# A change to a kernel

A Trainium2 kernel in raw Bass. Each change is traced through the code before it is run; then its result is given, and at the end why.

## The inputs

From the reference program:

~~~python
kernel_name = 'mk_macaron_d1_jaxref_r4_7e7b45'
_drawn_inputs = setup_inputs
def setup_inputs(seed: int=0):
    np.random.seed(seed)
    _w = jnp.asarray
    def _L0_attn_setup():
        import jax, jax.numpy as jnp
        import numpy as np
        DT = 0.01
        DAMP_MIN = 0.0005
        BATCH, SEQ, D_IN, N_STATE = (16, 512, 256, 128)
        key = jax.random.key(seed)
        k1, k2, k3, k4, k5 = jax.random.split(key, 5)
        u = jax.random.normal(k1, (BATCH, SEQ, D_IN), jnp.float32)
        A_real = jnp.minimum(jax.random.normal(k2, (N_STATE,), jnp.float32) * 0.1 - DAMP_MIN, -DAMP_MIN)
        A_imag = jax.random.normal(k3, (N_STATE,), jnp.float32)
        B = jax.random.normal(k4, (N_STATE, D_IN), jnp.float32) * 0.02
        C = jax.random.normal(k5, (D_IN, N_STATE), jnp.float32) * 0.02
        return {'u': u, 'A_real': A_real, 'A_imag': A_imag, 'B': B, 'C': C}
    _L0_attn_in = _L0_attn_setup()
    def _L0_ffn_setup():
        import jax, jax.numpy as jnp
        import numpy as np
        B, S, D, E, F = (2, 512, 256, 8, 1024)
        key = jax.random.key(seed)
        ks = jax.random.split(key, 4)
        return {'hidden_states': jax.random.normal(ks[0], (B, S, D), dtype=jnp.float32), 'Wr': jax.random.normal(ks[1], (D, E), dtype=jnp.float32) * (1.0 / np.sqrt(D)), 'W1': jax.random.normal(ks[2], (E, D, F), dtype=jnp.float32) * (1.0 / np.sqrt(D)), 'b1': jnp.zeros((E, F), dtype=jnp.float32), 'W2': jax.random.normal(ks[3], (E, F, D), dtype=jnp.float32) * (1.0 / np.sqrt(F)), 'b2': jnp.zeros((E, D), dtype=jnp.float32)}
    _L0_ffn_in = _L0_ffn_setup()
    _d = {'L0_attn_u': _L0_attn_in['u'], 'L0_attn_A_real': _L0_attn_in['A_real'], 'L0_attn_A_imag': _L0_attn_in['A_imag'], 'L0_attn_B': _L0_attn_in['B'], 'L0_attn_C': _L0_attn_in['C'], 'L0_ffn_Wr': _L0_ffn_in['Wr'], 'L0_ffn_W1': _L0_ffn_in['W1'], 'L0_ffn_b1': _L0_ffn_in['b1'], 'L0_ffn_W2': _L0_ffn_in['W2'], 'L0_ffn_b2': _L0_ffn_in['b2']}
    _x0 = _d['L0_attn_u']
    _d['L0_attn_u'] = jax.random.normal(jax.random.fold_in(jax.random.key(seed), 1), (1, 4096, 256), dtype=_x0.dtype)
    del _x0
    return _d
def setup_inputs(seed=0):
    import zlib
    import numpy as np
    out = dict(_drawn_inputs(seed))
    spreads = {'L0_ffn_b1': (0.0, 0.279), 'L0_ffn_b2': (0.0, 0.1)}
    factors = {}
    for name, (base, spread) in spreads.items():
        noise = np.random.default_rng([zlib.crc32(name.encode()), seed]).standard_normal(out[name].shape)
        drawn = base * np.exp(spread * noise) if base else spread * noise
        out[name] = jnp.asarray(drawn.astype(out[name].dtype))
    for name, factor in factors.items():
        out[name] = (out[name] * factor).astype(out[name].dtype)
    return out
~~~

## The kernel

This version passes the check below. Parts that the changes do not touch are left out, as marked.

~~~python
from contextlib import ExitStack
import concourse.bass as bass
from concourse import mybir
F32 = mybir.dt.float32
F16 = mybir.dt.float16
BF16 = mybir.dt.bfloat16
I32 = mybir.dt.int32
U32 = mybir.dt.uint32
U8 = mybir.dt.uint8
ALU = mybir.AluOpType
ACT = mybir.ActivationFunctionType
AX = mybir.AxisListType.X
ABSMAX = bass.bass_isa.ReduceOp.absmax
P = 128
T = 4096
D = 256
DC = D // P
E = 8
F = 1024
FC = F // P
N = 128
NJ = T // P
CH = 512
CT = CH // P
NC = T // CH
NT = NJ + E - 1
NTE = NT + NT % 2
LATE = 4
XS = 5
GR = 8
RING = 6
# ... lines 32 to 34 left out
SX = 2.0 ** 10
TOP = 2.0 ** 14
HB = float(D)
EXPONENT = 0x7F800000
# ... lines 39 to 45 stand in the diff
        self.engine, self.sem, self.n = engine, sem, 0
    def link(self, instruction):
        instruction.then_inc(self.sem, 1)
        self.n += 1
        self.engine.wait_ge(self.sem, self.n)
def macaron(nc, A):
# ... lines 52 to 56 left out
    with ctx:
        def sb(name, shape, dt=F32):
            return ctx.enter_context(nc.sbuf_tensor(name, shape, dt))
        def sem(name):
            return ctx.enter_context(nc.semaphore(name))
        ARENA = 15872
        big = sb("weights_arena", [P, 2 * E * WB + 4 * ARENA], U8)
# ... lines 64 to 70 stand in the diff
        one = sb("one", [P, 1])
        rev = sb("rev", [P, E])
# ... lines 73 to 79 left out
        b1t = sb("b1t", [P, E * FC])
        ev = sb("ev", [P, 24])
        turn = sb("turn", [P, 2, CH])
        back = sb("back", [P, 2, CH])
# ... lines 84 to 94 stand in the diff
        inv1 = sb("inv1", [P, E])
        inv2 = sb("inv2", [P, E])
        logits = sb("logits", [P, NJ, E])
# ... lines 98 to 101 left out
        eid = sb("eid", [P, NT], I32)
        def view(at, *shape, dt=F32):
            size = 1
            for s in shape:
                size *= s
            words = size // 2 if dt in (F16, BF16) else size
            assert at + words <= ARENA
            a = big[:, 2 * E * WB + 4 * at:2 * E * WB + 4 * (at + words)].bitcast(dt)
            names = "abcd"[:len(shape)]
            if len(shape) == 1:
                return a
            return a.rearrange("p (" + " ".join(names) + ") -> p " + " ".join(names),
                               **{n: s for n, s in zip(names, shape)})
        xall = view(0, NC, CT, D)
        xt = [view(8192 + k * DC * CH, DC, CH) for k in range(2)]
        xstat = view(10240, NJ, 6)
# ... lines 118 to 137 stand in the diff
        xn3 = [view(8192 + k * CT * D, CT, D) for k in range(2)]
        xt3 = view(10240, DC, CH)
        mod = view(11264, 2, CH)
# ... lines 141 to 152 left out
        bank = [ctx.enter_context(nc.psum_tensor(f"bank{k}", [P, 512], F32)) for k in range(8)]
        par_in = sem("par_in")
        xload = [sem(f"xload{c}") for c in range(NC)]
        wload = [sem(f"wload{t}") for t in range(NW)]
        iota_done = sem("iota_done")
# ... lines 158 to 160 left out
        dve_chain = sem("dve_chain")
# ... lines 162 to 164 left out
        a_stats = sem("a_stats")
# ... lines 166 to 171 left out
        a_t = sem("a_t")
        a_xt = sem("a_xt")
        a_lg = sem("a_lg")
        a_ve = sem("a_ve")
        w_sum = sem("w_sum")
# ... lines 177 to 183 stand in the diff
        s_gs = sem("s_gs")
        s_mi = sem("s_mi")
        inv_done = sem("inv_done")
        S = {}
        for ph in (1, 2):
            S[ph] = {k: sem(f"{k}_{ph}") for k in (
                "diff exps top onehot counts rec_ready rec_stored q1 starts pos row rowused sorted_sb b2in xn turned "
                "xt_hi xt m1 gelu h_hi hsplit m2 o_chain o").split()}
            S[ph]["gath"] = [sem(f"gath{k}_{ph}") for k in range(RING)]
            S[ph]["scat"] = [sem(f"scat{k}_{ph}") for k in range(RING)]
        sx = [sem(f"s_load{k}") for k in range(XS)]
        s_store = [sem(f"s_store{k}") for k in range(XS)]
        s_stats, s_un, s_ut, s_uts, s_g, s_in, s_hr, s_y, s_x2, s_st3, s_xn3, s_t3, s_xt3, s_lg, s_lgsb = (
            sem(n) for n in ("s_stats s_un s_ut s_uts s_g s_in s_hr s_y s_x2 s_st3 s_xn3 s_t3 s_xt3 s_lg "
# ... lines 198 to 203 stand in the diff
        def in_slot(k):
            return len(range(k, NT, RING))
        def weight_parts(e, which):
            a = big[:, (2 * e + which) * WB:(2 * e + which + 1) * WB].bitcast(F16)
            if which == 0:
                a = a.rearrange("p (h w) -> p h w", h=2)
            else:
# ... lines 211 to 223 stand in the diff
            def load_x(c):
                sp.dma_start(xall[:, c], u_chunks[c]).then_inc(xload[c], 16)
            load_x(0)
            sp.dma_start(wr[:], A["L0_ffn_Wr"].rearrange("(c p) e -> p c e", p=P)).then_inc(par_in, 16)
            sp.dma_start(araw[:, 0:1], A["L0_attn_A_real"].unsqueeze(1)).then_inc(par_in, 16)
# ... lines 229 to 261 stand in the diff
                sp.dma_start(xs[c], x1_chunks[c]).then_inc(sx[c], 16)
            for c in range(NC):
                sp.wait_ge(s_x2, c + 1)
                sp.dma_start(x2_chunks[c], xs[c % XS]).then_inc(s_store[c % XS], 16)
                new = c - 1 + XS
                if c >= 1 and new < NC:
                    sp.wait_ge(s_store[new % XS], 16 * (new // XS))
                    sp.wait_ge(s_xn3, c)
                    sp.dma_start(xs[new % XS], x1_chunks[new]).then_inc(sx[new % XS], 16)
            store_records(2)
            load_b2(2)
            for k in range(RING):
                sp.wait_ge(S[2]["scat"][k], 16 * in_slot(k))
# ... lines 275 to 281 stand in the diff
            def inv_std(slot, means, to, by, ready, n, done):
                pool.wait_ge(ready, n)
                chain.link(pool.tensor_tensor(to, ve[:, slot, :], mhalf[:, 0:CT], ALU.pow))
                pool.tensor_tensor(by, means, to, ALU.mult).then_inc(done, 1)
            def tile_starts(ph):
                pool.wait_ge(S[ph]["q1"], 1)
                pool.tensor_tensor(sval[:, :, 0, :], q1, tile_start[:].unsqueeze(2).to_broadcast([P, NJ, NTE]), ALU.mult) \
                    .then_inc(S[ph]["starts"], 1)
# ... lines 290 to 353 left out
        def _(act):
            def normalise(src, dst, biases, scales, ready, n, done):
# ... lines 356 to 358 left out
                last.then_inc(done, 1)
            def turned_x(c):
                act.wait_ge(a_t, c + 1)
                if c >= 2:
                    act.wait_ge(a_lg, c - 1)
                for d in range(DC):
# ... lines 365 to 418 stand in the diff
                    act.wait_ge(s["gath"][q % RING], q // RING * 32 + 32)
                    act.activation(xng[q % 2], xg[q % RING], ACT.Identity, bias=recf[:, q % RING, 0:1],
# ... lines 421 to 429 stand in the diff
                        if half == 0 and q >= 2:
                            act.wait_ge(s["hsplit"], q * 2 - 2)
                        for f in range(half * 4, half * 4 + 4):
                            src = bank[2 * (q % 2) + half][:, (f % 4) * P:(f % 4 + 1) * P]
# ... lines 434 to 439 stand in the diff
                if 0 <= c + 1 < NC:
                    act.wait_ge(s_ut, c + 2)
                    if c >= 0:
                        act.wait_ge(s_g, c + 1)
                    for d in range(DC):
                        last = act.copy(uts[:, d, :], bank[d][:])
                    last.then_inc(s_uts, 1)
# ... lines 447 to 472 left out
        @block.vector
        def _(dve):
# ... lines 475 to 481 stand in the diff
            dve.tensor_scalar(earlier[:], iota_r[:], part[:], None, ALU.is_gt)
            dve.memset(ones[:], 1.0)
            dve.memset(one[:], 1.0)
# ... lines 485 to 488 left out
            def row_stats(src, k, means, done):
# ... lines 490 to 496 left out
                dve.tensor_scalar(ve[:, k, :], mv[:, k, :, 1], EPS, None, ALU.add).then_inc(done, 1)
            def entry_stats(c):
                dve.wait_ge(xload[c], 16)
                for i in range(CT):
                    last = dve.bn_stats(xstat[:, c * CT + i, :], xall[:, c, i, :])
                last.then_inc(a_stats, 1)
                dve.wait_ge(a_stats, c + 1)
                for i in range(CT):
                    last = dve.bn_aggr(xmv[:, c * CT + i, :], xstat[:, c * CT + i, :])
# ... lines 506 to 530 stand in the diff
            entry_stats(2)
            col = lambda k: ev[:, k:k + 1]
# ... lines 533 to 552 left out
            def double(n):
                c0, s0 = turn[:, 0, 0:n], turn[:, 1, 0:n]
                cn, sn = turn[:, 0, n - 1:n], turn[:, 1, n - 1:n]
                dve.tensor_scalar(back[:, 0, 0:n], s0, sn, None, ALU.mult)
                link(dve.tensor_scalar(back[:, 1, 0:n], c0, sn, None, ALU.mult))
                dve.scalar_tensor_tensor(turn[:, 0, n:2 * n], c0, cn, back[:, 0, 0:n], ALU.mult, ALU.subtract)
                link(dve.scalar_tensor_tensor(turn[:, 1, n:2 * n], s0, cn, back[:, 1, 0:n], ALU.mult, ALU.add))
            def readout(part):
                col_a, col_b, how = (0, 1, ALU.subtract) if part == 0 else (1, 0, ALU.add)
# ... lines 562 to 585 stand in the diff
            over_e = lambda a: a.unsqueeze(2).to_broadcast([P, NJ, E])
            top = rt[5][:, 0:NJ]
# ... lines 588 to 607 left out
            def route_count(ph):
# ... lines 609 to 613 left out
                ends = ej(rt[4])[:, :, NJ - 1]
                dve.tensor_tensor(cnt[:, 1:E], ends[:, 1:E], ends[:, 0:E - 1], ALU.subtract)
# ... lines 616 to 626 stand in the diff
                link(dve.tensor_reduce(pos, swap(rt[2]), AX, ALU.add))
            def route_tiles(ph):
# ... lines 629 to 641 left out
            def route_rows(ph, g):
                for j in range(GR * g, GR * g + GR):
                    last = dve.tensor_scalar(onerow[:, j, :], iota_b[:], slot_f[:, j:j + 1], None, ALU.is_equal)
                last.then_inc(S[ph]["row"], 1)
            def route_owners(ph):
                ntc = view(12288, NT, E)
# ... lines 648 to 655 stand in the diff
                link(dve.tensor_reduce(halfp, je(rt[1]), AX, ALU.add))
                link(dve.reciprocal(halfp, halfp))
                dve.tensor_scalar(halfp, halfp, 0.5, None, ALU.mult).then_inc(s["rec_ready"], 1)
            def route_sorted(ph):
                s = S[ph]
                dve.wait_ge(s["rowused"], NJ // GR)
# ... lines 662 to 668 left out
                dve.tensor_scalar(sorti[:, :, 2], token, BIG, None, ALU.add).then_inc(s["sorted_sb"], 1)
            def ffn(ph):
# ... lines 671 to 776 stand in the diff
                    b = c - LATE
                    dve.wait_ge(s_lg, b + 1)
                    dve.tensor_copy(logits[:, b * CT:(b + 1) * CT, :],
                                    bank[5][:, 0:CT * E].rearrange("p (i e) -> p i e", e=E)).then_inc(s_lgsb, 1)
# ... lines 781 to 827 left out
        def _(pe):
            pe.wait_ge(const_done, 1)
            pe.wait_ge(par_in, 16 * NPAR)
# ... lines 831 to 837 stand in the diff
            def turn_rows(src, banks, done):
                for d in range(DC):
                    for i in range(CT):
                        last = pe.transpose(banks[d][:, i * P:(i + 1) * P], src[:, i, d * P:(d + 1) * P], ident[:])
                last.then_inc(done, 1)
# ... lines 843 to 854 left out
            for c in range(NC):
                if c + 1 < NC:
                    entry_turn(c + 1)
                if c == 0:
# ... lines 859 to 870 stand in the diff
                pe.wait_ge(s["onehot"], 1)
                if ph == 1:
                    pe.wait_ge(par_sb, 1 + DC)
# ... lines 874 to 879 left out
                for g in range(NJ // GR):
# ... lines 881 to 885 left out
                    last.then_inc(s["rowused"], 1)
                pe.wait_ge(s["sorted_sb"], 1)
            def ffn(ph):
                s = S[ph]
                def turn_tile(q):
# ... lines 891 to 896 stand in the diff
                    last.then_inc(s["turned"], 1)
                def weights_of(q):
# ... lines 899 to 904 stand in the diff
                            pe.wait_ge(s["gelu"], q * 2 - 3 + half)
                        blocks = [[big[:, bass.ds(w + 2 * (wpart * WE + d * F + f * P), 2 * P)].bitcast(F16)
# ... lines 907 to 909 left out
                        for f, weights in enumerate(blocks):
                            n = 0
                            for wpart in range(2):
                                for d in range(DC):
                                    for xpart in range(2 - wpart):
                                        last = pe.matmul(acc[:, f * P:(f + 1) * P], weights[wpart * DC + d],
                                                         xts[q % 2][:, xpart, d, :], start=(n == 0), stop=(n == 5))
                                        n += 1
                        last.then_inc(s["m1"], 1)
# ... lines 919 to 925 stand in the diff
                        parts = [[big[:, bass.ds(w + (WB + (2 * f + h) * 2 * D), 2 * D)].bitcast(F16) for h in range(2)] for f in fs]
                        for block_of in parts[0] + parts[1] + parts[2] + parts[3]:
                            pe.lower_ap(block_of)
                        for f, (high, low) in zip(fs, parts):
                            pe.matmul(acc, hs[q % 2][:, 0, f, :], high, start=(f == 0), stop=False)
                            pe.matmul(acc, hs[q % 2][:, 0, f, :], low, start=False, stop=False)
                            last = pe.matmul(acc, hs[q % 2][:, 1, f, :], high, start=False, stop=(f == FC - 1))
                    last.then_inc(s["m2"], 1)
# ... lines 934 to 943 stand in the diff
                        turn_tile(q + 2)
# ... lines 945 to 953 stand in the diff
                    b = c - 1
# ... lines 955 to 957 left out
                    for i in range(CT):
                        last = pe.matmul(bank[6 + i // 2][:, (i % 2) * D:(i % 2 + 1) * D],
                                         hr[b % 2][:, i * P:(i + 1) * P], ct[:], start=True, stop=True)
                    last.then_inc(s_y, 1)
# ... lines 962 to 1000 left out
~~~

## The check

Each version is built for the chip and then run in the instruction-level simulator with its race detector on. The run must end, and the outputs must be finite and agree with the reference within bounds. A version can fail by a data race, a semaphore race, a deadlock, NaN or inf, wrong values, a read of memory that it has not written, or a refusal by the build. The simulator fills memory that was never written with NaN and refuses most reads of bytes that still belong to an earlier tile.

## Change 1, to the kernel above

~~~diff
--- before.py
+++ after.py
@@ -39,7 +39,7 @@
 TINY = 1e-30
 WE = DC * F
 WB = 2 * WE * 2
-LAG = 4
+LAG = 2
 NW = 2 * E
 class Chain:
     def __init__(self, engine, sem):
@@ -64,7 +64,6 @@
         iota_r = sb("iota_r", [P, P])
         part = sb("part", [P, 1])
         part_i = sb("part_i", [P, 1], I32)
-        iota_i = sb("iota_i", [P, P], I32)
         ident = sb("ident", [P, P])
         earlier = sb("earlier", [P, P], BF16)
         ones = sb("ones", [P, P], BF16)
@@ -84,11 +83,19 @@
         rho = sb("rho", [P, 1])
         state = sb("state", [P, 2])
         wsum = sb("wsum", [P, NW])
-        bound = sb("bound", [P, NW + E])
-        wmag = bound[:, 0:NW]
+        bound = sb("bound", [P, E, 3])
         wscale = sb("wscale", [P, NW])
-        gtop = sb("gtop", [P, 1])
-        gall = sb("gall", [P, NW + E])
+        gtop = sb("gtop", [P, E])
+        gbc = sb("gbc", [P, P])
+        gall = sb("gall", [P, E, 3])
+        ginv = sb("ginv", [P, E, 3])
+        key = sb("key", [P, E])
+        ahead = sb("ahead", [P, E, E])
+        ahead_t = sb("ahead_t", [P, E, E])
+        rank = sb("rank", [P, E])
+        rank_step = sb("rank_step", [P, E])
+        order_f = sb("order_f", [P, E])
+        order = sb("order", [P, E], I32)
         xscale = sb("xscale", [P, E])
         hpow = sb("hpow", [P, E])
         hscale = sb("hscale", [P, E])
@@ -118,20 +125,21 @@
         xmv = view(10432, NJ, 2)
         xve = view(10496, NJ)
         xneg = view(10528, NJ)
-        gbc = view(12608, P)
+        iota_i = view(12992, P).bitcast(I32)
         onesf = view(13120, P)
-        dump = view(13312, DC * F, dt=BF16)
         sval = view(8192, NJ, 2, NTE, dt=BF16)
         q1 = view(9472, NJ, NTE, dt=BF16)
         onerow = view(10240, NJ, P, dt=BF16)
         rt = [view(14336 + 256 * k, E * NJ) for k in range(6)]
         hb = [view(k * 1024, FC, P) for k in range(2)]
-        b2b = view(2048, E * D)
-        hs = [view(4096 + k * 1024, 2, FC, P, dt=F16) for k in range(2)]
-        og = [view(6144 + k * D, D) for k in range(2)]
-        xg = [view(8192 + k * D, D) for k in range(RING)]
-        xng = [view(9728 + k * D, D) for k in range(2)]
-        xts = [view(10240 + k * 256, 2, DC, P, dt=F16) for k in range(2)]
+        hs = [view(2048 + k * 1024, 2, FC, P, dt=F16) for k in range(2)]
+        og = [view(4096 + k * D, D) for k in range(2)]
+        xg = [view(4608 + k * D, D) for k in range(RING)]
+        xng = [view(6144 + k * D, D) for k in range(2)]
+        xts = [view(6656 + k * 256, 2, DC, P, dt=F16) for k in range(2)]
+        b2b = view(7168, E * D)
+        late_raw = 9216
+        dump = view(13312, DC * F, dt=BF16)
         xs = [view(k * CT * D, CT, D) for k in range(XS)]
         uns = [view(5120 + k * CT * D, CT, D) for k in range(2)]
         uts = view(7168, DC, CH)
@@ -177,7 +185,7 @@
         w_sc = sem("w_sc")
         w_hi = sem("w_hi")
         w_lo = sem("w_lo")
-        g_in = sem("g_in")
+        order_done = sem("order_done")
         g_t = sem("g_t")
         g_max = sem("g_max")
         g_all = sem("g_all")
@@ -198,6 +206,7 @@
                              "s_lgsb").split())
         W1 = A["L0_ffn_W1"].rearrange("e (c p) f -> e p c f", p=P)
         W2 = A["L0_ffn_W2"].rearrange("e (c p) d -> e p c d", p=P)
+        B1 = A["L0_ffn_b1"].rearrange("e (c p) -> e p c", p=P)
         u_chunks = u.rearrange("(n i p) d -> n p i d", p=P, i=CT)
         x1_chunks = x1_dram.rearrange("(n i p) d -> n p i d", p=P, i=CT)
         x2_chunks = x2_dram.rearrange("(n i p) d -> n p i d", p=P, i=CT)
@@ -211,13 +220,18 @@
                 a = a.rearrange("p (f h d) -> p h f d", f=FC, h=2)
             return a[:, 0], a[:, 1]
         def raw(e, which):
-            a = big[:, (2 * e + which + LAG) * WB:(2 * e + which + LAG + 1) * WB].bitcast(F32)
+            n = 2 * e + which
+            if n + LAG < NW:
+                a = big[:, (n + LAG) * WB:(n + LAG + 1) * WB].bitcast(F32)
+            else:
+                a = view(late_raw + (n + LAG - NW) * WB // 4, WB // 4)
             return a if which == 0 else a.rearrange("p (f d) -> p f d", f=FC)
+        def gbank(e, step):
+            return 6 + step if e else 5
         braw = view(14336, D)
         craw = view(14592, DC, N)
-        b1raw = view(14848, P)[0:E * FC]
         araw = sb("araw", [P, 2])
-        NPAR = 6
+        NPAR = 5
         block = ctx.enter_context(nc.Block())
         @block.sync
         def _(sp):
@@ -229,33 +243,37 @@
             sp.dma_start(araw[:, 1:2], A["L0_attn_A_imag"].unsqueeze(1)).then_inc(par_in, 16)
             sp.dma_start(braw, A["L0_attn_B"]).then_inc(par_in, 16)
             sp.dma_start(craw, A["L0_attn_C"].rearrange("(c p) n -> p c n", p=P)).then_inc(par_in, 16)
-            sp.dma_start(b1raw, A["L0_ffn_b1"].rearrange("e (c p) -> (e c) p", p=P)).then_inc(par_in, 16)
-            for c in (1, 2):
+            for c in range(1, NC):
                 load_x(c)
-            for e in range(E):
-                for c in {1: (3, 4, 5), 2: (6, 7)}.get(e, ()):
-                    load_x(c)
-                if e >= E - 2:
-                    sp.wait_ge(a_t, (e - E + 3) * NC // 2)
-                    sp.wait_ge(a_stats, (e - E + 3) * NC // 2)
-                for which, W in enumerate((W1, W2)):
-                    at = (2 * e + which + LAG) * WB
-                    sp.dma_start(big[:, at:at + WB].bitcast(F32).rearrange("p (c f) -> p c f", c=W.shape[2]), W[e]) \
-                        .then_inc(wload[2 * e + which], 16)
+            def load_expert(r):
+                e = sp.value_load(order[0:1, r:r + 1], min_val=0, max_val=E - 1)
+                sp.dma_start(raw(r, 0).rearrange("p (c f) -> p c f", c=DC),
+                             W1[bass.ds(e, 1)].rearrange("o p c f -> (o p) c f")).then_inc(wload[2 * r], 16)
+                sp.dma_start(raw(r, 1), W2[bass.ds(e, 1)].rearrange("o p c d -> (o p) c d")).then_inc(wload[2 * r + 1], 16)
+                sp.dma_start(b1t[:, r * FC:(r + 1) * FC], B1[bass.ds(e, 1)].rearrange("o p c -> (o p) c"),
+                             allow_slow_non_contiguous=True) \
+                    .then_inc(wload[2 * r + 1], 16)
             def load_b2(ph):
                 sp.wait_ge(S[ph]["sorted_sb"], 1)
-                if ph == 1:
-                    sp.wait_ge(w_lo, 2 * (E - 2) + 2)
-                else:
+                if ph == 2:
                     for k in range(XS):
                         sp.wait_ge(s_store[k], 16 * len(range(k, NC, XS)))
-                sp.dma_start(b2b, A["L0_ffn_b2"].rearrange("e d -> (e d)").partition_broadcast(P)) \
-                    .then_inc(S[ph]["b2in"], 16)
+                for r in range(E):
+                    e = sp.value_load(order[0:1, r:r + 1], min_val=0, max_val=E - 1)
+                    sp.dma_start(b2b[:, r * D:(r + 1) * D],
+                                 A["L0_ffn_b2"][bass.ds(e, 1)].rearrange("o d -> (o d)").partition_broadcast(P)) \
+                        .then_inc(S[ph]["b2in"], 16)
             def store_records(ph):
                 sp.wait_ge(S[ph]["rec_ready"], 1)
                 sp.dma_start(rec_dram[ph].rearrange("(p j) k -> p j k", p=P), records[:]).then_inc(S[ph]["rec_stored"], 16)
+            sp.wait_ge(order_done, 1)
+            load_expert(0)
+            load_expert(1)
             store_records(1)
             load_b2(1)
+            for r in range(2, E):
+                sp.wait_ge(w_lo, 2 * r - 2)
+                load_expert(r)
             for k in range(RING):
                 sp.wait_ge(S[1]["scat"][k], 16 * in_slot(k))
             for c in range(XS):
@@ -275,7 +293,7 @@
         @block.gpsimd
         def _(pool):
             chain = Chain(pool, pool_chain)
-            pool.iota(iota_i[:], [[1, P]], base=0, channel_multiplier=0).then_inc(iota_done, 1)
+            pool.iota(iota_i, [[1, P]], base=0, channel_multiplier=0).then_inc(iota_done, 1)
             pool.iota(part_i[:], [[0, 1]], base=0, channel_multiplier=1).then_inc(iota_done, 1)
             pool.memset(mhalf[:], -0.5).then_inc(iota_done, 1)
             pool.wait_ge(iota_done, 3)
@@ -365,54 +383,37 @@
                     last = act.copy(xt[c % 2][:, d, :], bank[2 * (c % 2) + d][:])
                 last.then_inc(a_xt, 1)
             def row_sums(e, which):
-                act.wait_ge(wload[2 * e + which], 16)
-                src = raw(e, which)
-                to = dump if which == 0 else dump.rearrange("p (f d) -> p f d", f=FC)
                 n = 2 * e + which
+                act.wait_ge(wload[n], 16 if which == 0 else 32)
                 if n:
                     act.wait_ge(w_sum, n)
-                act.activation(to, src, ACT.Abs, accum_out=wsum[:, n:n + 1]).then_inc(w_sum, 1)
+                to = dump if which == 0 else dump.rearrange("p (f d) -> p f d", f=FC)
+                act.activation(to, raw(e, which), ACT.Abs, accum_out=wsum[:, n:n + 1]).then_inc(w_sum, 1)
             def high_part(e, which):
                 hi, lo = weight_parts(e, which)
                 n = 2 * e + which
                 act.wait_ge(w_sc, e + 1)
-                if e >= 2:
+                if n >= LAG:
                     act.wait_ge(w_lo, n - LAG + 1)
                 act.activation(hi, raw(e, which), ACT.Copy, scale=wscale[:, n:n + 1]).then_inc(w_hi, 1)
             def odds(ph):
                 act.wait_ge(S[ph]["diff"], 1)
                 act.activation(rt[1], rt[0], ACT.Exp).then_inc(S[ph]["exps"], 1)
-            turned_x(0)
-            turned_x(1)
-            row_sums(0, 0)
-            turned_x(2)
-            row_sums(0, 1)
-            turned_x(3)
-            high_part(0, 0)
-            high_part(0, 1)
-            turned_x(4)
-            row_sums(1, 0)
-            row_sums(1, 1)
-            turned_x(5)
-            high_part(1, 0)
-            row_sums(2, 0)
-            turned_x(6)
-            high_part(1, 1)
-            row_sums(2, 1)
-            turned_x(7)
-            for e in range(2, E):
-                high_part(e, 0)
-                if e + 1 < E:
-                    row_sums(e + 1, 0)
-                    row_sums(e + 1, 1)
-                high_part(e, 1)
-                if e == 3:
-                    odds(1)
+            for c in range(NC):
+                turned_x(c)
+            odds(1)
+            def prepare(k):
+                if 0 <= k < 4 * (E - 1):
+                    (row_sums if k % 4 < 2 else high_part)(1 + k // 4, k % 2)
             def ffn(ph):
                 s = S[ph]
                 act.activation(spare[:], mhalf[:, 0:1], ACT.Gelu)
+                if ph == 1:
+                    row_sums(0, 0)
+                    row_sums(0, 1)
+                    high_part(0, 0)
+                    high_part(0, 1)
                 act.wait_ge(s["sorted_sb"], 1)
-                act.wait_ge(inv_done, 1)
                 def norm(q):
                     if q >= 2:
                         act.wait_ge(s["turned"], q - 1)
@@ -421,9 +422,14 @@
                                    scale=recf[:, q % RING, 1:2]).then_inc(s["xn"], 1)
                 norm(0)
                 norm(1)
+                if ph == 1:
+                    prepare(0)
+                    prepare(1)
                 for q in range(NT):
                     if q + 2 < NT:
                         norm(q + 2)
+                    if ph == 1 and q % 4 == 0 and q < 4 * E:
+                        act.wait_ge(inv_done, q // 4 + 1)
                     e = act.value_load(eid[0:1, q:q + 1], min_val=0, max_val=E - 1)
                     for half in range(2):
                         act.wait_ge(s["m1"], q * 2 + half + 1)
@@ -434,6 +440,8 @@
                             last = act.activation(hb[q % 2][:, f, :], src, ACT.Gelu,
                                                   bias=b1t[:, bass.ds(e * FC + f, 1)], scale=inv1[:, bass.ds(e, 1)])
                         last.then_inc(s["gelu"], 1)
+                    if ph == 1:
+                        prepare(q + 2)
             ffn(1)
             act.activation(spare[:], mhalf[:, 0:1], ACT.Exp)
             for c in range(-2, NC + 2):
@@ -475,7 +483,7 @@
             chain = Chain(dve, dve_chain)
             link = chain.link
             dve.wait_ge(iota_done, 2)
-            dve.tensor_copy(iota_r[:], iota_i[:])
+            dve.tensor_copy(iota_r[:], iota_i)
             link(dve.tensor_copy(part[:], part_i[:]))
             dve.memset(onesf, 1.0)
             dve.tensor_scalar(ident[:], iota_r[:], part[:], None, ALU.is_equal).then_inc(const_done, 1)
@@ -506,25 +514,27 @@
                 return last
             def weight_scales(e):
                 two = slice(2 * e, 2 * e + 2)
+                mag = bound[:, e, 0:2]
                 dve.wait_ge(w_sum, 2 * e + 2)
+                dve.wait_ge(wload[2 * e + 1], 32)
+                dve.tensor_reduce(bound[:, e, 2:3], b1t[:, e * FC:(e + 1) * FC], AX, ALU.max, apply_absolute_value=True)
                 link(dve.tensor_scalar(wsum[:, two], wsum[:, two], TINY, 1.0 / TOP, ALU.max, ALU.mult))
-                link(dve.tensor_scalar(wmag[:, two].bitcast(I32), wsum[:, two].bitcast(I32), EXPONENT, None,
-                                       ALU.bitwise_and))
-                dve.reciprocal(wscale[:, two], wmag[:, two]).then_inc(w_sc, 1)
-            def low_part(e, which):
+                link(dve.tensor_scalar(mag.bitcast(I32), wsum[:, two].bitcast(I32), EXPONENT, None, ALU.bitwise_and))
+                dve.reciprocal(wscale[:, two], mag).then_inc(w_sc, 1)
+            def low_part(e, which, half):
                 hi, lo = weight_parts(e, which)
                 n = 2 * e + which
+                part_of = slice(half * DC * F // 2, (half + 1) * DC * F // 2) if which == 0 else slice(half * FC // 2, (half + 1) * FC // 2)
                 dve.wait_ge(w_hi, n + 1)
-                dve.scalar_tensor_tensor(lo, raw(e, which), wscale[:, n:n + 1], hi, ALU.mult, ALU.subtract) \
-                    .then_inc(w_lo, 1)
+                last = dve.scalar_tensor_tensor(lo[:, part_of], raw(e, which)[:, part_of], wscale[:, n:n + 1],
+                                                hi[:, part_of], ALU.mult, ALU.subtract)
+                if half == 1:
+                    last.then_inc(w_lo, 1)
             entry_stats(0)
             dve.wait_ge(par_t, 1)
             for c in range(DC):
                 dve.scalar_tensor_tensor(wrc[:, c, :], bank[5][:, E * FC:E * FC + E], -1.0 / D, wr[:, c, :], ALU.mult,
                                          ALU.add).then_inc(par_sb, 1)
-            link(dve.tensor_copy(b1t[:], bank[5][:, 0:E * FC]))
-            link(dve.tensor_reduce(bound[:, NW:NW + E], b1t[:].rearrange("p (e c) -> p e c", c=FC), AX, ALU.max,
-                                   apply_absolute_value=True))
             dve.tensor_copy(bt[:], bank[4][:, 0:DC * N].rearrange("p (c n) -> p c n", c=DC))
             dve.tensor_copy(ct[:], bank[4][:, DC * N:DC * N + D]).then_inc(par_sb, 1)
             entry_stats(1)
@@ -562,24 +572,26 @@
                 tmp = aa[:, part, :]
                 link(dve.tensor_scalar(tmp, turn[:, col_b, :], col(15), None, ALU.mult))
                 link(dve.scalar_tensor_tensor(back[:, part, :], turn[:, col_a, :], col(14), tmp, ALU.mult, how))
-            def bounds_up():
-                dve.wait_ge(g_t, 1)
-                link(dve.tensor_reduce(gtop[0:NW + E, :], bank[7][0:NW + E, 0:P], AX, ALU.max))
-                dve.tensor_scalar(gbc[0:NW + E, :], onesf[0:NW + E, :], gtop[0:NW + E, :], None, ALU.mult) \
-                    .then_inc(g_max, 1)
-            def product_scales():
-                of = lambda t, k: t[:, 0:NW].rearrange("p (e k) -> p k e", k=2)[:, k, :]
-                dve.wait_ge(g_all, 1)
-                link(dve.tensor_copy(gall[:], bank[7][:, 256:256 + NW + E]))
-                dve.tensor_scalar(inv1[:], of(gall, 0), 1.0 / SX, None, ALU.mult)
-                link(dve.scalar_tensor_tensor(hpow[:], of(gall, 0), 2 * HB * TOP, gall[:, NW:NW + E], ALU.mult, ALU.add))
-                link(dve.tensor_scalar(hpow[:].bitcast(I32), hpow[:].bitcast(I32), EXPONENT, None, ALU.bitwise_and))
-                link(dve.scalar_tensor_tensor(inv2[:], of(gall, 1), 1.0 / TOP, hpow[:], ALU.mult, ALU.mult))
-                link(dve.reciprocal(gall[:], gall[:]))
-                link(dve.scalar_tensor_tensor(xscale[:], of(wmag, 0), SX, of(gall, 0), ALU.mult, ALU.mult))
-                dve.scalar_tensor_tensor(hscale[:], of(wmag, 1), TOP, of(gall, 1), ALU.mult, ALU.mult)
-                link(dve.reciprocal(hpow[:], hpow[:]))
-                dve.tensor_tensor(hscale[:], hscale[:], hpow[:], ALU.mult).then_inc(inv_done, 1)
+            def bounds_up(e):
+                dve.wait_ge(g_t, e + 1)
+                link(dve.tensor_reduce(gtop[0:3, e:e + 1], bank[gbank(e, 0)][0:3, 256:256 + P], AX, ALU.max))
+                dve.tensor_scalar(gbc[0:3, :], iota_r[0:3, :], 0.0, gtop[0:3, e:e + 1], ALU.mult, ALU.add).then_inc(g_max, 1)
+            def product_scales(e):
+                one_of = slice(e, e + 1)
+                g1, g2, gb = (gall[:, e, k:k + 1] for k in range(3))
+                dve.wait_ge(g_all, e + 1)
+                link(dve.tensor_copy(gall[:, e, :], bank[gbank(e, 1)][:, 400:403]))
+                dve.tensor_scalar(inv1[:, one_of], g1, 1.0 / SX, None, ALU.mult)
+                dve.reciprocal(ginv[:, e, :], gall[:, e, :])
+                link(dve.scalar_tensor_tensor(hpow[:, one_of], g1, 2 * HB * TOP, gb, ALU.mult, ALU.add))
+                link(dve.tensor_scalar(hpow[:, one_of].bitcast(I32), hpow[:, one_of].bitcast(I32), EXPONENT, None,
+                                       ALU.bitwise_and))
+                dve.scalar_tensor_tensor(inv2[:, one_of], g2, 1.0 / TOP, hpow[:, one_of], ALU.mult, ALU.mult)
+                dve.scalar_tensor_tensor(xscale[:, one_of], bound[:, e, 0:1], SX, ginv[:, e, 0:1], ALU.mult, ALU.mult)
+                link(dve.scalar_tensor_tensor(hscale[:, one_of], bound[:, e, 1:2], TOP, ginv[:, e, 1:2], ALU.mult, ALU.mult))
+                link(dve.reciprocal(hpow[:, one_of], hpow[:, one_of]))
+                link(dve.tensor_tensor(hscale[:, one_of], hscale[:, one_of], hpow[:, one_of], ALU.mult))
+                dve.sem_inc(inv_done, 1)
             je = lambda a: a.rearrange("p (j e) -> p j e", e=E)
             ej = lambda a: a.rearrange("p (e j) -> p e j", e=E)
             swap = lambda a: a.rearrange("p (e j) -> p j e", e=E)
@@ -616,11 +628,28 @@
                 link(dve.tensor_copy(cnt[:, 0:1], ends[:, 0:1]))
                 link(dve.tensor_scalar(tiles.bitcast(I32), cnt, float(P - 1), None, ALU.add))
                 link(dve.tensor_scalar(tend.bitcast(I32), tiles.bitcast(I32), 7, None, ALU.arith_shift_right))
+                dve.tensor_tensor(cnt, ends, cnt, ALU.subtract)
                 link(dve.tensor_copy(tiles, tend.bitcast(I32)))
-                link(dve.tensor_tensor_scan(tend, one[:].to_broadcast([P, E]), tiles, 0.0, ALU.mult, ALU.add))
-                link(dve.tensor_tensor(tiles, tend, tiles, ALU.subtract))
-                link(dve.tensor_tensor(cnt, ends, cnt, ALU.subtract))
-                link(dve.scalar_tensor_tensor(base, tiles, float(P), cnt, ALU.mult, ALU.subtract))
+                if ph == 1:
+                    link(dve.scalar_tensor_tensor(key[:], tiles, 2.0 * E, rev[:], ALU.mult, ALU.add))
+                    link(dve.tensor_tensor(ahead[:], key[:].unsqueeze(1).to_broadcast([P, E, E]),
+                                           key[:].unsqueeze(2).to_broadcast([P, E, E]), ALU.is_gt))
+                    link(dve.tensor_reduce(rank[:], ahead[:], AX, ALU.add))
+                    dve.tensor_tensor(ahead[:], ahead[:], tiles.unsqueeze(1).to_broadcast([P, E, E]), ALU.mult)
+                    link(dve.tensor_tensor(ahead_t[:], rank[:].unsqueeze(1).to_broadcast([P, E, E]),
+                                           iota_r[:, 0:E].unsqueeze(2).to_broadcast([P, E, E]), ALU.is_equal))
+                    dve.tensor_reduce(base, ahead[:], AX, ALU.add)
+                    link(dve.tensor_tensor(ahead_t[:], ahead_t[:], iota_r[:, 0:E].unsqueeze(1).to_broadcast([P, E, E]),
+                                           ALU.mult))
+                    link(dve.tensor_reduce(order_f[:], ahead_t[:], AX, ALU.add))
+                    dve.tensor_copy(order[:], order_f[:]).then_inc(order_done, 1)
+                    link(dve.tensor_tensor(tend, base, tiles, ALU.add))
+                    dve.tensor_tensor(rank_step[:, 0:E - 1], rank[:, 1:E], rank[:, 0:E - 1], ALU.subtract)
+                    link(dve.scalar_tensor_tensor(base, base, float(P), cnt, ALU.mult, ALU.subtract))
+                else:
+                    link(dve.tensor_tensor_scan(tend, one[:].to_broadcast([P, E]), tiles, 0.0, ALU.mult, ALU.add))
+                    link(dve.tensor_tensor(tiles, tend, tiles, ALU.subtract))
+                    link(dve.scalar_tensor_tensor(base, tiles, float(P), cnt, ALU.mult, ALU.subtract))
                 link(dve.tensor_tensor(rt[2], rt[2], bank[5][:, 0:256], ALU.add))
                 link(dve.tensor_tensor(ej(rt[2]), ej(rt[2]), base.unsqueeze(2).to_broadcast([P, E, NJ]), ALU.add))
                 link(dve.tensor_tensor(ej(rt[2]), ej(rt[2]), onehot.rearrange("p (j e) -> p e j", e=E), ALU.mult))
@@ -648,8 +677,14 @@
                 link(dve.tensor_tensor(ntc, iota_r[:, 0:NT].unsqueeze(2).to_broadcast([P, NT, E]),
                                        tend.unsqueeze(1).to_broadcast([P, NT, E]), ALU.is_ge))
                 eidf = view(12800, NT)
-                link(dve.tensor_reduce(eidf, ntc, AX, ALU.add))
-                dve.tensor_scalar(eid[:], eidf, float(E - 1), None, ALU.min)
+                if ph == 1:
+                    link(dve.tensor_reduce(eidf, ntc, AX, ALU.add))
+                    dve.tensor_scalar(eid[:], eidf, float(E - 1), None, ALU.min)
+                else:
+                    link(dve.tensor_tensor(ntc[:, :, 0:E - 1], ntc[:, :, 0:E - 1],
+                                           rank_step[:, 0:E - 1].unsqueeze(1).to_broadcast([P, NT, E - 1]), ALU.mult))
+                    link(dve.tensor_reduce(eidf, ntc[:, :, 0:E - 1], AX, ALU.add))
+                    dve.tensor_scalar(eid[:], eidf, rank[:, 0:1], None, ALU.add)
             def route_weigh(ph):
                 s = S[ph]
                 dve.wait_ge(s["exps"], 1)
@@ -671,106 +706,102 @@
                 s = S[ph]
                 dve.wait_ge(s["sorted_sb"], 1)
                 experts = {}
-                def split_x(q):
-                    e = experts[q] = dve.value_load(eid[0:1, q:q + 1], min_val=0, max_val=E - 1)
-                    dve.wait_ge(s["turned"], q + 1)
-                    if q >= 2:
-                        dve.wait_ge(s["m1"], q * 2 - 2)
+                def split_x(q, part_of):
+                    if part_of == 0:
+                        experts[q] = dve.value_load(eid[0:1, q:q + 1], min_val=0, max_val=E - 1)
+                        dve.wait_ge(s["turned"], q + 1)
+                        if q >= 2:
+                            dve.wait_ge(s["m1"], q * 2 - 2)
                     src = bank[6 + q % 2][:, 0:DC * P].rearrange("p (c t) -> p c t", c=DC)
-                    sc = xscale[:, bass.ds(e, 1)]
-                    dve.tensor_scalar(xts[q % 2][:, 0], src, sc, None, ALU.mult).then_inc(s["xt_hi"], 1)
-                    dve.wait_ge(s["xt_hi"], q + 1)
-                    dve.scalar_tensor_tensor(xts[q % 2][:, 1], src, sc, xts[q % 2][:, 0], ALU.mult, ALU.subtract) \
-                        .then_inc(s["xt"], 1)
-                def split_h(q):
+                    sc = xscale[:, bass.ds(experts[q], 1)]
+                    if part_of == 0:
+                        dve.tensor_scalar(xts[q % 2][:, 0], src, sc, None, ALU.mult).then_inc(s["xt_hi"], 1)
+                    else:
+                        dve.wait_ge(s["xt_hi"], q + 1)
+                        dve.scalar_tensor_tensor(xts[q % 2][:, 1], src, sc, xts[q % 2][:, 0], ALU.mult, ALU.subtract) \
+                            .then_inc(s["xt"], 1)
+                def split_h(q, half, part_of):
                     sc = hscale[:, bass.ds(experts[q], 1)]
-                    if q >= 2:
-                        dve.wait_ge(s["m2"], q - 1)
-                    for half in range(2):
-                        f = slice(4 * half, 4 * half + 4)
+                    f = slice(4 * half, 4 * half + 4)
+                    if part_of == 0:
+                        if half == 0 and q >= 2:
+                            dve.wait_ge(s["m2"], q - 1)
                         dve.wait_ge(s["gelu"], q * 2 + half + 1)
                         dve.tensor_scalar(hs[q % 2][:, 0, f, :], hb[q % 2][:, f, :], sc, None, ALU.mult) \
                             .then_inc(s["h_hi"], 1)
+                    else:
                         dve.wait_ge(s["h_hi"], q * 2 + half + 1)
                         dve.scalar_tensor_tensor(hs[q % 2][:, 1, f, :], hb[q % 2][:, f, :], sc,
                                                  hs[q % 2][:, 0, f, :], ALU.mult, ALU.subtract).then_inc(s["hsplit"], 1)
                 def result(q):
                     e = experts[q]
                     if q == 0:
-                        dve.wait_ge(s["b2in"], 16)
+                        dve.wait_ge(s["b2in"], 16 * E)
                     dve.wait_ge(s["m2"], q + 1)
                     if q >= 2:
                         dve.wait_ge(s["scat"][(q - 2) % RING], (q - 2) // RING * 16 + 16)
-                    o, acc = og[q % 2], bank[4 + q % 2]
-                    i2 = inv2[:, bass.ds(e, 1)]
-                    dve.scalar_tensor_tensor(o, acc[:, 0:D], i2, b2b[:, bass.ds(e * D, D)], ALU.mult, ALU.add) \
-                        .then_inc(s["o_chain"], 1)
+                    dve.scalar_tensor_tensor(og[q % 2], bank[4 + q % 2][:, 0:D], inv2[:, bass.ds(e, 1)],
+                                             b2b[:, bass.ds(e * D, D)], ALU.mult, ALU.add).then_inc(s["o_chain"], 1)
+                def residual(q):
+                    o = og[q % 2]
                     dve.wait_ge(s["o_chain"], q + 1)
                     dve.scalar_tensor_tensor(o, o, recf[:, q % RING, 2:3], xg[q % RING], ALU.mult, ALU.add) \
                         .then_inc(s["o"], 1)
-                split_x(0)
-                split_x(1)
-                split_h(0)
-                for q in range(NT):
+                for q in range(-2, NT):
+                    r = (q + 4) // 4
+                    weighs = ph == 1 and 1 <= r < E
+                    if weighs and q % 4 == 1:
+                        bounds_up(r)
+                    if weighs and q % 4 == 2 and q > 0:
+                        product_scales(r)
                     if q + 2 < NT:
-                        split_x(q + 2)
+                        split_x(q + 2, 0)
+                    if q < -1:
+                        split_x(q + 2, 1)
+                        continue
                     if q + 1 < NT:
-                        split_h(q + 1)
-                    result(q)
-                    if ph == 1:
-                        if 8 <= q < 17:
-                            double(1 << (q - 8))
-                        if q == 18:
-                            link(dve.memset(state[:], 0.0))
-                        if q in (20, 22):
-                            readout((q - 20) // 2)
-            entry_stats(3)
-            weight_scales(0)
-            low_part(0, 0)
-            low_part(0, 1)
-            entry_stats(4)
-            entry_stats(5)
-            weight_scales(1)
-            entry_stats(6)
-            link(entry_stats(7))
+                        split_h(q + 1, 0, 0)
+                    if ph == 1 and q % 4 == 3 and 1 <= (q + 5) // 4 < E:
+                        weight_scales((q + 5) // 4)
+                    if q + 2 < NT:
+                        split_x(q + 2, 1)
+                    if q + 1 < NT:
+                        split_h(q + 1, 0, 1)
+                        split_h(q + 1, 1, 0)
+                        if weighs and q >= 0:
+                            low_part(r, q % 4 // 2, q % 2)
+                        split_h(q + 1, 1, 1)
+                    if q >= 0:
+                        result(q)
+                    if q >= 0:
+                        residual(q)
+            for c in range(3, NC):
+                last = entry_stats(c)
+            link(last)
             dve.tensor_scalar(xneg, xmv[:, :, 0], -1.0, None, ALU.mult)
             dve.tensor_scalar(xve, xmv[:, :, 1], EPS, None, ALU.add).then_inc(a_ve, 1)
-            low_part(1, 0)
-            low_part(1, 1)
-            weight_scales(2)
+            for k in range(9):
+                double(1 << k)
+            dve.memset(state[:], 0.0)
+            readout(0)
+            readout(1)
             dve.wait_ge(a_lg, NC)
             link(dve.tensor_copy(logits[:], bank[6][:, 0:NJ * E].rearrange("p (j e) -> p j e", e=E)))
             route_choose(1)
-            low_part(2, 0)
-            weight_scales(3)
-            low_part(2, 1)
             route_count(1)
-            low_part(3, 0)
-            weight_scales(4)
-            low_part(3, 1)
             route_tiles(1)
-            low_part(4, 0)
-            weight_scales(5)
-            route_rows(1, 0)
-            route_rows(1, 1)
-            low_part(4, 1)
-            route_rows(1, 2)
-            route_rows(1, 3)
+            for g in range(NJ // GR):
+                route_rows(1, g)
             route_weigh(1)
-            low_part(5, 0)
-            weight_scales(6)
-            low_part(5, 1)
             route_owners(1)
+            weight_scales(0)
             route_sorted(1)
-            low_part(6, 0)
-            weight_scales(7)
-            dve.wait_ge(w_sc, E)
-            dve.sem_inc(g_in, 1)
-            low_part(6, 1)
-            bounds_up()
-            low_part(7, 0)
-            product_scales()
-            low_part(7, 1)
+            bounds_up(0)
+            low_part(0, 0, 0)
+            low_part(0, 0, 1)
+            product_scales(0)
+            low_part(0, 1, 0)
+            low_part(0, 1, 1)
             ffn(1)
             for c in range(-2, NC + LATE):
                 if c >= LATE:
@@ -831,7 +862,6 @@
             for c in range(DC):
                 pe.transpose(bank[4][:, c * N:(c + 1) * N], braw[:, c * P:(c + 1) * P], ident[:])
                 pe.transpose(bank[4][:, DC * N + c * P:DC * N + (c + 1) * P], craw[:, c, :], ident[:])
-            pe.transpose(bank[5][:, 0:E * FC], b1raw, ident[0:E * FC, 0:E * FC])
             for c in range(DC):
                 last = pe.matmul(bank[5][:, E * FC:E * FC + E], onesf, wr[:, c, :], start=(c == 0), stop=(c == DC - 1))
             last.then_inc(par_t, 1)
@@ -859,12 +889,12 @@
                     pe.wait_ge(par_sb, DC)
                 pe.wait_ge(a_xt, c + 1)
                 route_logits(xt[c % 2], wrc, bank[6][:, c * CT * E:(c + 1) * CT * E], a_lg)
-            def largest_bounds():
-                pe.wait_ge(g_in, 1)
-                pe.transpose(bank[7][0:NW + E, 0:P], bound[:], ident[:]).then_inc(g_t, 1)
-                pe.wait_ge(g_max, 1)
-                pe.matmul(bank[7][:, 256:256 + NW + E], gbc[0:NW + E, :], ident[0:NW + E, 0:NW + E], start=True,
-                          stop=True).then_inc(g_all, 1)
+            def bounds_turned(e):
+                pe.wait_ge(w_sc, e + 1)
+                pe.transpose(bank[gbank(e, 0)][0:3, 256:256 + P], bound[:, e, :], ident[:]).then_inc(g_t, 1)
+            def bounds_all(e):
+                pe.wait_ge(g_max, e + 1)
+                pe.matmul(bank[gbank(e, 1)][:, 400:403], gbc[0:3, :], ident[0:3, 0:3], start=True, stop=True).then_inc(g_all, 1)
             def route(ph):
                 s = S[ph]
                 onehot = rt[3][:, 0:E * NJ // 2].bitcast(BF16)
@@ -891,6 +921,8 @@
                     pe.wait_ge(s["xn"], q + 1)
                     if q >= 2:
                         pe.wait_ge(s["xt"], q - 1)
+                    if ph == 1 and 4 <= q < 4 * E and q % 4 < 2:
+                        pe.wait_ge(g_max if q % 4 == 0 else inv_done, q // 4 + 1)
                     for d in range(DC):
                         last = pe.transpose(bank[6 + q % 2][:, d * P:(d + 1) * P], xng[q % 2][:, d * P:(d + 1) * P],
                                             ident[:])
@@ -899,6 +931,8 @@
                     return pe.snap(pe.value_load(eid[0:1, q:q + 1], min_val=0, max_val=E - 1) * (2 * WB))
                 def product1(q, w):
                     pe.wait_ge(s["xt"], q + 1)
+                    if ph == 1 and q % 4 == 0 and q < 4 * E:
+                        pe.wait_ge(w_lo, q // 2 + 1)
                     for half in range(2):
                         acc = bank[2 * (q % 2) + half]
                         if q >= 2:
@@ -919,7 +953,9 @@
                 def product2(q, w):
                     acc = bank[4 + q % 2][:, 0:D]
                     if q >= 2:
-                        pe.wait_ge(s["o"], q - 1)
+                        pe.wait_ge(s["o_chain"], q - 1)
+                    if ph == 1 and q % 4 == 0 and q < 4 * E:
+                        pe.wait_ge(w_lo, q // 2 + 2)
                     for half in range(2):
                         pe.wait_ge(s["hsplit"], q * 2 + half + 1)
                         fs = range(4 * half, 4 * half + 4)
@@ -934,10 +970,10 @@
                 turn_tile(0)
                 turn_tile(1)
                 w = weights_of(0)
-                if ph == 1:
-                    pe.wait_ge(w_lo, NW)
                 product1(0, w)
                 for q in range(NT):
+                    r = (q + 4) // 4
+                    weighs = ph == 1 and 1 <= r < E
                     if q + 1 < NT:
                         w_next = weights_of(q + 1)
                     if q + 2 < NT:
@@ -945,9 +981,16 @@
                     if q + 1 < NT:
                         product1(q + 1, w_next)
                     product2(q, w)
+                    if weighs and q % 4 == 0:
+                        pe.wait_ge(s["xt"], q + 3)
+                        bounds_turned(r)
+                    if weighs and q % 4 == 1:
+                        pe.wait_ge(s["xt"], q + 3)
+                        bounds_all(r)
                     w = w_next
             route(1)
-            largest_bounds()
+            bounds_turned(0)
+            bounds_all(0)
             ffn(1)
             for c in range(-1, NC + 3):
                 if 1 <= c <= NC:
~~~

### Trace

1. Hunks in order.
- `LAG` 4→2. `iota_i` moves to arena 12992. New small tiles: `bound`/`gall`/`ginv` [P,E,3], `gbc`, `key`, `ahead`, `rank`, `order`.
- Arena map: `hs` 2048, `og` 4096, `xg` 4608, `xng` 6144, `xts` 6656, `b2b` 7168, `late_raw` 9216.
- `g_in` becomes `order_done`. `raw` gets a late branch, `gbank` picks bank 5, 6 or 7, `NPAR` 6→5.
- SP: all x loads first, then experts by rank, with dynamic W1, W2, b1 and b2 slices.
- ACT: `prepare` inside `ffn(1)`. DVE: per-expert scales, ranks, halved `low_part`, interleaved splits. PE: `bounds_turned`, `bounds_all`, moved `w_lo` waits, `o`→`o_chain`.

2. Arena, in words. `WB` is 8192 bytes = 2048 words. `hb` 0–2048, `hs` 2048–4096, `og` to 4608, `xg` (6×256) to 6144, `xng` to 6656, `xts` to 7168, `b2b` to 9216, raw n=14 at 9216–11264, n=15 to 13312, `dump` to 14336, `rt` to 15872. They are disjoint. `iota_i` 12992–13120 ends where `onesf` begins. Raw(7) overwrites `onesf`, but `bounds_up` now reads `iota_r` instead, and the printed onesf matmul finishes before `par_t`.

3. Raw slots. Raw n sits in slot n+2; `high_part` n writes slot n, which held raw n−2, and waits `w_lo` ≥ n−1, reached when `low_part` n−2 ends. For n=2: `w_lo` ≥ 1. For n=15: `w_lo` ≥ 14. Only half 1 increments `w_lo`; half 0 precedes it on DVE, a strict FIFO queue by the Trainium skill (ScalarE page), and both halves together cover the whole part. Closed.

4. Do the two DMAs on `wload[2r+1]` mix? W2 and b1 each add 16, and both readers wait 32, the full total. The Trainium skill's DMA page warns only of intermediate counts. `wload[2r]` gets one DMA and a wait of 16. `b2in` gets 8×16 and a wait of `16 * E`. `par_in` gets wr, two araw, braw and craw: 80 = 16·5. `par_sb` still reaches DC+1.

5. Rank arithmetic. `ahead[i,j]` is key[j] > key[i]; its row sum is the rank, and its sum weighted by `tiles` is the starting tile. `ahead_t[a,b]` is rank[b]==a times b, whose sum is `order[a]`. The unlinked multiply of `ahead` lies before the linked `ahead_t` compare, so `base` reads finished data. `base*128 - cnt` uses cnt = ends − cnt, the old expression. `tend` is unsorted in phase 1, yet the count of `tend <= q` is still the rank. An empty expert ranks last with tend = total. In phase 2, rank[0] plus the sum of `rank_step` over finished experts telescopes to the rank. Distinct `rev` values are assumed; that line is left out.

6. Can tile q need a rank above q//4? There are at least 32 tiles over 8 experts in descending order, so the first r hold at least 4r. Hence rank r first appears at q ≥ 4r. Tiles past the end are clamped to 7, used only after q=28. PE waits `w_lo` ≥ q//2+1 and q//2+2 at q%4==0: 3 and 4 at q=4; 15 and 16 at q=28. These are `low_part` of expert q//4. Closed.

7. ACT and DVE counts, r=1. `prepare(0)`, `prepare(1)` are row_sums(1,·); DVE at q=−1 (−1%4=3) runs `weight_scales(1)`, w_sum ≥ 4. `prepare(2)` at the end of ACT q=0 is `high_part(1,0)`, w_sc ≥ 2 and w_lo ≥ 1; DVE q=0 waits w_hi ≥ 3. DVE q=2 waits w_hi ≥ 4, given at ACT q=1. Middle: `weight_scales(2)` at DVE q=3 waits w_sum ≥ 6, given at ACT q=3, whose load waited only w_lo ≥ 2. Last: `load_expert(7)` waits w_lo ≥ 12 (DVE q=19), row_sums(7,·) at ACT q=22 and 23, scales at DVE q=23, high parts at 24 and 25, low parts at 24 to 27. No cycle.

8. Banks 6 and 7. At PE q=0 the `xt` ≥ 3 wait means DVE finished reading bank 6 for tile 2; the transpose then goes to columns 256:384. DVE q=1 reads it and raises `g_max` to 2. Tile 4, the next into bank 6, waits `g_max` ≥ 2. At PE q=1, `xt` ≥ 4 frees bank 7; `bounds_all(1)` writes 400:403, DVE q=2 reads it, and tile 5 waits `inv_done` ≥ 2. At the end, r=7 is guarded by tiles 28 and 29, inside `q < 4 * E`. Bank × quadrant exclusion, required by the Trainium skill's PSUM page, is kept.

9. Does that interlock deadlock? PE reaches `bounds_all(1)` after product2(1), which needs hsplit from DVE q=0, and `xt` ≥ 4 from DVE q=1. DVE q=1 needs gelu(2), hence product1(2), issued before product2(1). DVE then waits `g_all` at q=2 with everything PE needs already issued. `xt` ≥ q+3 needs `split_x(q+2, 1)`, which sits behind gelu(q+1), whose product1 is earlier on PE. It closes.

10. Expert 0 on bank 5. `bounds_turned(0)` follows `sorted_sb`, so the routing reads are over. product2(1) writes bank 5 only after hsplit ≥ 3, which DVE gives after `product_scales(0)`. Before `sorted_sb`, DVE needs w_sum ≥ 2 and wload[1] ≥ 32; SP issues `load_expert(0)` ahead of the sorted wait and ACT runs row_sums(0,·) ahead of its own.

11. Scales. `xscale[rank 1]` is written at the top of DVE q=2, before split_x(4,0). ACT waits `inv_done` ≥ 2 at q=4. `ginv` is unlinked but followed by linked instructions. `gbc` is rewritten only after `g_all` of the former expert. The formulas equal the old ones. `gbc[0:3]` against a 3×3 identity gives [128,3].

12. Other moves. product2 waiting `o_chain` ≥ q−1 covers the only read of acc of q−2. `xg` and `hs` now overlap `xall` in phase 1 and `xs`/`uns` in phase 2. The gather lines are left out; a gather needs the sorted indices, and in phase 2 the stored x2, which would order both. `readout` now runs before `ffn(1)`: its result is in `back`, an own tile, and `aa` is only its temporary there; where `aa` lies is left out. `double` reaches 512 columns at k=8.

13. Builder. `"o p c f -> (o p) c f"` merges a size-1 dimension whose stride does not match; whether it is accepted is not printed. Tile growth is about 0.8 KiB and the full total cannot be formed.

14. Every printed count closes. The riskiest new access is the bounds traffic in banks 6 and 7 under running tiles, closed by `pe.wait_ge(g_max if q % 4 == 0 else inv_done, q // 4 + 1)`. Remaining doubt lies in unseen arena views and the builder's handling of dynamic slices. The forecast is a pass.

Verdict before the run: it passes the check (chance of passing: 77 in 100).

### Result

The version passed the check. It also gave the right result on a Trainium2 chip.

## Why change 1 passed

A near version failed with a data race:

~~~text
PsumBankConflict: PSUM bank conflict (core 0): PE WRITE(bank7) and the earlier DVE READ(bank7) both use PSUM bank 7, partitions 0-31, and nothing orders them: the earlier instruction is DVE instruction #232 and engine PE is only synchronized with DVE instructions through #229.
Prior Instruction I-8034 : DVE TensorCopy wait:S[g_all]>=1 out=[dt.float32@gall_set:[[24, 128], [1, 3]]] in=[dt.float32@bank7_set+400:[[512, 128], [1, 3]]]  update:S[dve_chain]++1
[cut]
~~~

From that version to this one:

~~~diff
--- before.py
+++ after.py
@@ -227,4 +227,6 @@
                 a = view(late_raw + (n + LAG - NW) * WB // 4, WB // 4)
             return a if which == 0 else a.rearrange("p (f d) -> p f d", f=FC)
+        def gbank(e, step):
+            return 6 + step if e else 5
         braw = view(14336, D)
         craw = view(14592, DC, N)
@@ -573,5 +575,5 @@
             def bounds_up(e):
                 dve.wait_ge(g_t, e + 1)
-                link(dve.tensor_reduce(gtop[0:3, e:e + 1], bank[7][0:3, 256:256 + P], AX, ALU.max))
+                link(dve.tensor_reduce(gtop[0:3, e:e + 1], bank[gbank(e, 0)][0:3, 256:256 + P], AX, ALU.max))
                 dve.tensor_scalar(gbc[0:3, :], iota_r[0:3, :], 0.0, gtop[0:3, e:e + 1], ALU.mult, ALU.add).then_inc(g_max, 1)
             def product_scales(e):
@@ -579,5 +581,5 @@
                 g1, g2, gb = (gall[:, e, k:k + 1] for k in range(3))
                 dve.wait_ge(g_all, e + 1)
-                link(dve.tensor_copy(gall[:, e, :], bank[7][:, 400:403]))
+                link(dve.tensor_copy(gall[:, e, :], bank[gbank(e, 1)][:, 400:403]))
                 dve.tensor_scalar(inv1[:, one_of], g1, 1.0 / SX, None, ALU.mult)
                 dve.reciprocal(ginv[:, e, :], gall[:, e, :])
@@ -749,4 +751,8 @@
                     r = (q + 4) // 4
                     weighs = ph == 1 and 1 <= r < E
+                    if weighs and q % 4 == 1:
+                        bounds_up(r)
+                    if weighs and q % 4 == 2 and q > 0:
+                        product_scales(r)
                     if q + 2 < NT:
                         split_x(q + 2, 0)
@@ -768,8 +774,4 @@
                     if q >= 0:
                         result(q)
-                    if weighs and q % 4 == 0:
-                        bounds_up(r)
-                    if weighs and q % 4 == 1:
-                        product_scales(r)
                     if q >= 0:
                         residual(q)
@@ -890,8 +892,8 @@
             def bounds_turned(e):
                 pe.wait_ge(w_sc, e + 1)
-                pe.transpose(bank[7][0:3, 256:256 + P], bound[:, e, :], ident[:]).then_inc(g_t, 1)
+                pe.transpose(bank[gbank(e, 0)][0:3, 256:256 + P], bound[:, e, :], ident[:]).then_inc(g_t, 1)
             def bounds_all(e):
                 pe.wait_ge(g_max, e + 1)
-                pe.matmul(bank[7][:, 400:403], gbc[0:3, :], ident[0:3, 0:3], start=True, stop=True).then_inc(g_all, 1)
+                pe.matmul(bank[gbank(e, 1)][:, 400:403], gbc[0:3, :], ident[0:3, 0:3], start=True, stop=True).then_inc(g_all, 1)
             def route(ph):
                 s = S[ph]
@@ -920,4 +922,6 @@
                     if q >= 2:
                         pe.wait_ge(s["xt"], q - 1)
+                    if ph == 1 and 4 <= q < 4 * E and q % 4 < 2:
+                        pe.wait_ge(g_max if q % 4 == 0 else inv_done, q // 4 + 1)
                     for d in range(DC):
                         last = pe.transpose(bank[6 + q % 2][:, d * P:(d + 1) * P], xng[q % 2][:, d * P:(d + 1) * P],
@@ -977,9 +981,11 @@
                     if q + 1 < NT:
                         product1(q + 1, w_next)
+                    product2(q, w)
                     if weighs and q % 4 == 0:
+                        pe.wait_ge(s["xt"], q + 3)
                         bounds_turned(r)
                     if weighs and q % 4 == 1:
+                        pe.wait_ge(s["xt"], q + 3)
                         bounds_all(r)
-                    product2(q, w)
                     w = w_next
             route(1)
~~~

The easiest place to break is the maximum exchange between PE and DVE in PSUM banks that the tiles also use. The rule, from the PSUM page and the message, is that two engines touching one bank in the same partitions must be ordered.

In the near version every expert used bank 7. The message's `wait:S[g_all]>=1` with source `bank7_set+400` is `dve.tensor_copy(gall[:, e, :], ...)` of `product_scales(0)`. The PE writer is not named. It is likely `turn_tile(1)`, whose destination `bank[6 + q % 2]` is bank 7 and which waited only on `xn`.

Here `gbank` returns 5 for expert 0. The next writer of bank 5 is `product2(1)`, behind `hsplit` 3, which DVE gives only after the linked copy of `product_scales(0)`.

For later experts `pe.wait_ge(s["xt"], q + 3)` clears DVE's tile reads first. Then `pe.wait_ge(g_max if q % 4 == 0 else inv_done, q // 4 + 1)` holds tiles 4 and 5 at value 2, up to tiles 28 and 29 at value 8. The message shows only the expert 0 case; the near version lacked these waits too, but no message printed here shows a later expert failing without them.

The trace in hindsight. The forecast was right. Step 10 decided it for expert 0, the case in the message; step 8 covers the later experts. One false citation: step 3, "by the Trainium skill (ScalarE page)". The strict FIFO statement for VectorE is on the PSUM and TensorE pages; the order of the two halves stands. The values recounted in steps 2 to 11 hold, among them `w_lo` 12 at DVE q=19 and `double` reaching 512 columns in step 12. Step 14 ranked banks 6 and 7 under running tiles as riskiest, while the near run failed at expert 0. Steps 5, 12 and 13 leaned on left-out lines (`rev`, the gathers, where `aa` lies) or on the builder. The pass settles the rearrange and the space doubt, and shows no race from the unseen views.

To carry over. When scratch exchanges between PE and DVE are placed in PSUM banks that a pipeline also uses, find for each DVE read the next PE write of that bank, the first exchange before the loop included, and name the semaphore value that the write waits for.
